# A change to a kernel

A Trainium2 kernel in raw Bass. Each change is traced through the code before it is run; then its result is given, and at the end why.

## The inputs

From the reference program:

~~~python
kernel_name = 'mk_gnn_resnorm_d4_gnn_r8_6d6cba'
~~~

The reference program's inputs, by name, type and shape:

~~~text
x: float32 [6250, 128]
src: int32 [106250]
dst: int32 [106250]
edge_attr_16: float32 [106250, 16]
edge_attr_4: float32 [106250, 4]
edge_attr_64: float32 [106250, 64]
node_vec1: float32 [6250, 1]
L0_gnn_Wl0: float32 [128, 256]
L0_gnn_bl0: float32 [256]
L0_gnn_Wr0: float32 [128, 256]
L0_gnn_g0: float32 [256]
L0_gnn_b0: float32 [256]
L0_gnn_Wl1: float32 [256, 256]
L0_gnn_bl1: float32 [256]
L0_gnn_Wr1: float32 [256, 256]
L0_gnn_g1: float32 [256]
L0_gnn_b1: float32 [256]
L0_gnn_Wp: float32 [256, 128]
L0_gnn_bp: float32 [128]
L2_gnn_W_sc0: float32 [32, 32]
L2_gnn_W_sc1: float32 [32, 32]
L2_gnn_W_l1_0: float32 [32, 32]
L2_gnn_W_l1_1: float32 [32, 32]
L2_gnn_W_fc1: float32 [64, 64]
L2_gnn_W_fc2: float32 [64, 128]
L2_gnn_W_l2_A0: float32 [32, 32]
L2_gnn_W_l2_B0: float32 [32, 32]
L2_gnn_W_l2_C1: float32 [32, 32]
L2_gnn_W_l2_D1: float32 [32, 32]
L2_gnn_W_l3_A: float32 [32, 1]
L2_gnn_W_l3_B: float32 [32, 1]
L3_gnn_W_ep: float32 [16, 16]
L3_gnn_b_ep: float32 [16]
L3_gnn_W_lin: float32 [128, 128]
L3_gnn_W_edge: float32 [16, 128]
L3_gnn_att_src: float32 [4, 32]
L3_gnn_att_dst: float32 [4, 32]
L3_gnn_att_edge: float32 [4, 32]
L3_gnn_bias: float32 [128]
L3_gnn_ln_g: float32 [128]
L3_gnn_ln_b: float32 [128]
~~~

## The kernel

This version passes the check below. Parts that the changes do not touch are left out, as marked.

~~~python
from contextlib import ExitStack
import numpy as np
import concourse.bass as bass
from concourse import mybir
F32 = mybir.dt.float32
I32 = mybir.dt.int32
BF16 = mybir.dt.bfloat16
ALU = mybir.AluOpType
ACT = mybir.ActivationFunctionType
AX_X = mybir.AxisListType.X
P = 128
N = 6250
E = 106250
D = 128
TILES = -(-N // P)
NP = TILES * P
# ... lines 17 to 23 left out
SLOTS = 2 * U
# ... lines 25 to 30 left out
HID = 256
# ... lines 32 to 36 left out
G = 7
GROUPS = TILES // G
XW = 132
HW = 136
HR = HW + D
# ... lines 42 to 45 left out
SPAN = 48
SIZES = (2, 7, 8, 10, 9, 13)
NG = len(SIZES)
# ... lines 49 to 65 left out
class Chain:
    def __init__(self, eng, sem, base=0, took=None):
        self.eng, self.sem, self.base, self.n, self.took = eng, sem, base, 0, took
    def put(self, ins):
        ins.then_inc(self.sem, 1)
        self.n += 1
    def sync(self):
        self.eng.wait_ge(self.sem, self.base + self.n)
        if self.took is not None:
            self.eng.sem_inc(self.took, 1)
    def __call__(self, ins):
        self.put(ins)
        self.sync()
def build(nc, a, out):
    ctx = ExitStack()
    def dram(name, shape, dt=F32):
        return nc.dram_tensor(name, shape, dt).ap()
    with ctx:
        def sb(name, shape, dt=F32, where=ctx):
            return where.enter_context(nc.sbuf_tensor(name, shape, dt))
        t = {
            "rc": dram("rc_tab", (NP,)),
            "h0": dram("h0_tab", (NP, HID)),
            "srt": dram("sorted_nodes", (NP, 4), I32),
            "edge": dram("edge_tab", (EBP * EF,)),
# ... lines 91 to 98 stand in the diff
            "dstS": sb("dstS", [P, EROWS]),
            "iota": sb("iota", [P, P]),
# ... lines 101 to 108 left out
            "stepT": sb("stepT", [1, EROWS // 4], I32),
            "rank": sb("rank_i", [P, TILES], I32),
            "sval": sb("sval", [P, TILES, 4], I32),
            "perm": sb("perm", [P, TILES], I32),
# ... lines 113 to 117 left out
            "span_at": sb("span_at", [P, 2, TILES], I32),
            "span_src": sb("span_src", [P, TILES, SPAN + 2 * NG + 2], I32),
            "tile_max": sb("tile_max", [1, TILES]),
            "turns": sb("turns", [1, 2, 8], I32),
            "spans": sb("spans", [1, 1], I32),
            "plan": sb("plan", [P, TILES]),
            "plan_q": sb("plan_q", [1, 4, 8]),
            "plan_i": sb("plan_i", [1, 2, 8], I32),
# ... lines 126 to 132 left out
def eights(eng, work):
    with eng.Fori(0, BODIES // 4) as i:
# ... lines 135 to 155 left out
def setup(nc, a, t, s):
    QUART = EROWS // 4
    with ExitStack() as ctx:
        def sb(name, shape, dt=F32):
            return ctx.enter_context(nc.sbuf_tensor(name, shape, dt))
        sem = Semaphores(nc, ctx, "su_")
# ... lines 162 to 185 left out
        first_in, edges_in = sem("first_in"), sem("edges_in")
        iotas, own = sem("iotas"), sem("own")
# ... lines 188 to 191 left out
        def _(sp):
            sp.dma_start(first_i[:], a["first"].partition_broadcast(P)).then_inc(first_in, 16)
            for n, name in enumerate(("src", "dst")):
                sp.dma_start(edge_i[:, n], a[name].rearrange("(c p k) -> p c k", p=P, k=P)).then_inc(edges_in, 16)
# ... lines 196 to 217 left out
        def _(dve):
# ... lines 219 to 233 left out
            dve.wait_ge(edges_in, 32)
# ... lines 235 to 258 left out
            do.put(dve.tensor_copy(s["sval"][:, :, 0], node_i[:]))
# ... lines 260 to 268 left out
class LayerNorm:
    def __init__(self, ctx, nc, new_sem, name):
        sb = lambda n, shape: ctx.enter_context(nc.sbuf_tensor(f"{name}_ln_{n}", shape, F32))
        sem = lambda n: new_sem(f"ln_{n}")
        self.stats, self.mv = sb("stats", [P, G, 6]), sb("mv", [P, G, 2])
        self.var, self.std, self.junk = sb("var", [P, G]), sb("std", [P, G]), sb("junk", [P, D])
        self.own, self.var_ready, self.std_ready = sem("own"), sem("var_ready"), sem("std_ready")
        self.free, self.ready, self.took = sem("free"), sem("ready"), sem("took")
# ... lines 277 to 282 left out
    def vector(self, dve, v, out, sumsq=False):
        with dve.Fori(0, GROUPS) as g:
            self.group(dve, g, v, out, sumsq)
    def group(self, dve, g, v, out, sumsq=False):
        per_group = 3 * G + 1 + G * sumsq
        do = Chain(dve, self.own, g * per_group)
        rows = [v[:, bass.ds(g * G + u, 1)].rearrange("p o d -> p (o d)") for u in range(G)]
        for u in range(G):
            do.put(dve.bn_stats(self.stats[:, u], rows[u]))
        do.sync()
        dve.sem_inc(self.took, 1)
        for u in range(G):
            do.put(dve.bn_aggr(self.mv[:, u], self.stats[:, u]))
        do.sync()
        dve.tensor_scalar(self.var[:], self.mv[:, :, 1], 1e-5, None, ALU.add).then_inc(self.var_ready, 1)
        dve.wait_ge(self.std_ready, g + 1)
        do(dve.reciprocal(self.var[:], self.std[:]))
        dve.wait_ge(self.free, g + 1)
        for u in range(G):
            do.put(dve.tensor_scalar(out(g, u)[:, 0:D], rows[u], self.mv[:, u, 0:1], self.var[:, u:u + 1],
                                     ALU.subtract, ALU.mult))
        do.sync()
        if sumsq:
            for u in range(G):
                do(dve.tensor_tensor_reduce(out=self.junk[:], in0=out(g, u)[:, 0:D], in1=out(g, u)[:, 0:D],
                                            scale=1.0, scalar=0.0, op0=ALU.mult, op1=ALU.add,
                                            accum_out=out(g, u)[:, D:D + 1]))
        dve.sem_inc(self.ready, 1)
        assert do.n == per_group
# ... lines 312 to 321 left out
def sage_first(nc, a, t, s):
    PRE = 4
    with ExitStack() as ctx:
        def sb(name, shape, dt=F32):
            return ctx.enter_context(nc.sbuf_tensor(f"s0_{name}", shape, dt))
        sem = Semaphores(nc, ctx, "s0_")
        ps = ctx.enter_context(nc.psum_tensor("s0_ps", [P, 8, 512], F32))
        agg = sb("agg", [P, TILES, P + 1])
        rows = sb("rows", [P, SLOTS, D])
# ... lines 331 to 362 left out
        h_psum, h_ready, w_psum, w_ready = sem("h_psum"), sem("h_ready"), sem("w_psum"), sem("w_ready")
# ... lines 364 to 374 left out
        def _(sp):
# ... lines 376 to 401 left out
            for u in range(G):
                sp.wait_ge(stored[u], 16 * GROUPS)
            sp.wait_ge(h0_out, 16 * GROUPS)
# ... lines 405 to 411 left out
        def _(pool):
            for n in range(STEPS):
                if n % 4 == 0 and n >= SLOTS:
                    pool.wait_ge(step_done, n + 4 + CREDIT - SLOTS)
                pool.indirect_dma_start(rows[:, n % SLOTS, :], None, a["x"],
                                        bass.IndirectOffsetOnAxis(ap=s["srcS"][:, n:n + 1], axis=0)).then_inc(gathered[n % SLOTS], 16)
        @block.scalar
        def _(act):
# ... lines 420 to 425 left out
            for k in range(BODIES):
                h, nxt = k % BUFS, (k + AHEAD) % BUFS
                act.wait_ge(h_psum, k + 1)
                act.activation(hT[:], ps[:, 5, 0:2 * P], ACT.Silu, scale=1.0 / 8).then_inc(h_ready, 1)
# ... lines 430 to 432 left out
                act.activation(wrow[:, h, :, 0:D], ps[:, 7, :].rearrange("p (n d) -> p n d", n=WB), ACT.Copy,
                               scale=SILU_NORM / 8).then_inc(w_ready, 1)
# ... lines 435 to 437 left out
                act.wait_ge(w_ready, k + 2)
# ... lines 439 to 456 left out
        def _(pe):
# ... lines 458 to 460 left out
            def steps(k, lo, hi):
                for u in range(lo, hi):
# ... lines 463 to 469 left out
                    pe.matmul(ps[:, u % 4, 0:P], rows[:, slot], onehot[:, u], start=True, stop=True).then_inc(step_done, 1)
            for k in range(BODIES):
                h, i = k % BUFS, k // BUFS
                pe.wait_ge(es_in[h], 16 * i + 16)
                pe.wait_ge(h_ready, k + 1)
# ... lines 475 to 482 left out
                pe.wait_ge(h_ready, k + 2)
                pe.wait_ge(w_ready, k + 1)
# ... lines 485 to 501 left out
            for n in range(TILES):
                if n >= 4:
                    pe.wait_ge(summed, n - 3)
                pe.matmul(ps[:, n % 4, 0:HID], agg[:, n, 0:P], wl[:], start=True, stop=True).then_inc(dense_ready, 1)
        @block.vector
        def _(dve):
            dve.memset(w1d[:], 0.0).then_inc(w1d_zero, 1)
            dve.memset(w2d[:], 0.0).then_inc(w1d_zero, 1)
            dve.memset(agg[:], 0.0).then_inc(agg_zero, 1)
            dve.sem_inc(h_ready, 1)
            dve.sem_inc(w_ready, 1)
# ... lines 513 to 536 left out
            def body(k, i, h, whole):
# ... lines 538 to 557 left out
                dve.tensor_copy(erow[:, h, :, 4:5], src8[:, bass.ds(k, 1)].rearrange("p o g -> p g o")).then_inc(src_ready, 1)
# ... lines 559 to 584 left out
def sage_second(nc, a, t, s):
    PAIRS = -(-TILES // 2)
    QUADS4 = -(-TILES // 4)
    with ExitStack() as ctx:
        def sb(name, shape, dt=F32):
            return ctx.enter_context(nc.sbuf_tensor(f"s1_{name}", shape, dt))
        sem = Semaphores(nc, ctx, "s1_")
        ps = ctx.enter_context(nc.psum_tensor("s1_ps", [P, 8, 512], F32))
        yT = sb("yT", [P, 2, NP])
        rcb = sb("rcb", [P, NP])
        agg = sb("agg", [P, 2, NP])
        rows = sb("rows", [P, SLOTS, 3 * HID], BF16)
# ... lines 597 to 611 left out
        bp = sb("bp", [1, D])
        bias = onehot[:, 0:2].rearrange("p u n -> p (u n)").bitcast(F32)
# ... lines 614 to 620 stand in the diff
        oh = sb("oh", [P, 4, P], BF16)
        cum = sb("cum", [P, 5, P], BF16)
# ... lines 623 to 628 left out
        rank = sb("rank", [P, TILES])
# ... lines 630 to 635 left out
        h_psum, h_ready, w_psum, w_ready = sem("h_psum"), sem("h_ready"), sem("w_psum"), sem("w_ready")
        hin_in = [sem(f"hin_in{u}_") for u in range(4)]
        own = sem("own")
# ... lines 639 to 646 left out
        deg_ready, dmax_ready, plan_ready, span_in = sem("deg_ready"), sem("dmax_ready"), sem("plan_ready"), sem("span_in")
        mean_ready, dense_ready, sum_ready, relu_ready = (sem("mean_ready"), sem("dense_ready"), sem("sum_ready"),
                                                          sem("relu_ready"))
# ... lines 650 to 656 stand in the diff
        half = lambda f: slice(f * P, (f + 1) * P)
        TURN = 2
        HIST = TURN + QUADS4 + 2
        CONST = TURN + PAIRS + 4
        OWN = CONST + 3
        PLACE = OWN + 1
# ... lines 663 to 669 stand in the diff
            sp.wait_ge(w1d_zero, 2)
            side_weights(sp, a, w1d, w2d, w_in)
# ... lines 672 to 675 left out
            sp.dma_start(s["sval"][:].bitcast(F32)[:, :, 3:4], a["attr"].rearrange("(t p) o -> p t o", p=P),
# ... lines 677 to 689 left out
            for n in range(G):
                sp.dma_start(xin[:, n], a["x"][n * P:(n + 1) * P, :]).then_inc(x_in[n], 16)
            sp.wait_ge(sorted_out, 16 * TILES)
            sp.dma_start(sback[:], t["srt"].rearrange("(t p) f -> p t f", p=P)).then_inc(sorted_in, 16)
            for n in range(G, TILES):
# ... lines 695 to 705 stand in the diff
        @block.gpsimd
        def _(pool):
            for n in range(STEPS):
                if n % 4 == 0 and n >= SLOTS:
                    pool.wait_ge(step_done, n + 4 + CREDIT - SLOTS)
                pool.indirect_dma_start(rows[:, n % SLOTS, :], None, t["ys"],
                                        bass.IndirectOffsetOnAxis(ap=s["srcS"][:, n:n + 1], axis=0)).then_inc(gathered[n % SLOTS], 16)
            pool.wait_ge(rank_ready, 1)
            pool.wait_ge(attr_in, 16)
            for n in range(TILES):
                pool.indirect_dma_start(t["srt"][:, :], bass.IndirectOffsetOnAxis(ap=s["rank"][:, n:n + 1], axis=0),
                                        s["sval"][:, n, :], None).then_inc(sorted_out, 16)
            pool.wait_ge(deg_ready, 1)
            pool.partition_all_reduce(dmax[:], s["sdeg"][:], P, bass.bass_isa.ReduceOp.max).then_inc(dmax_ready, 1)
            pool.wait_ge(plan_ready, 1)
# ... lines 721 to 726 stand in the diff
                h, nxt, j = k % BUFS, (k + AHEAD) % BUFS, k - TURN
                act.wait_ge(h_psum, k + 1)
                act.activation(hT[:], ps[:, 5, 0:2 * P], ACT.Silu, scale=1.0 / 8).then_inc(h_ready, 1)
# ... lines 730 to 732 left out
                act.activation(wrow[:, h, :, 0:D], ps[:, 7, :].rearrange("p (n d) -> p n d", n=WB), ACT.Copy,
                               scale=SILU_NORM / 8).then_inc(w_ready, 1)
                if 0 <= j < PAIRS:
                    wide = min(256, NP - 256 * j)
# ... lines 737 to 752 left out
                act.wait_ge(w_ready, k + 2)
# ... lines 754 to 767 left out
        def _(pe):
# ... lines 769 to 801 left out
            for k in range(BODIES):
                h, i = k % BUFS, k // BUFS
                pe.wait_ge(es_in[h], 16 * i + 16)
                pe.wait_ge(h_ready, k + 1)
                pe.matmul(ps[:, 5, 0:2 * P], w1d[:], es[:, h, 0:2 * P], start=True, stop=True).then_inc(h_psum, 1)
                steps(k, 0, 4)
                pe.wait_ge(h_ready, k + 2)
                pe.wait_ge(w_ready, k + 1)
# ... lines 810 to 866 left out
        def _(dve):
# ... lines 868 to 870 left out
            dve.memset(agg[:], 0.0).then_inc(agg_zero, 1)
            dve.sem_inc(h_ready, 1)
            dve.sem_inc(w_ready, 1)
# ... lines 874 to 942 left out
                    do.put(dve.tensor_copy(s["sval"][:, :, 1], ps[:, 4, P:P + TILES]))
                    do.put(dve.tensor_copy(s["sval"][:, :, 2], s["deg"][:]))
# ... lines 945 to 962 left out
                    do(dve.tensor_copy(s["rank"][:], rank[:]))
# ... lines 964 to 1024 left out
            def order():
                dve.wait_ge(sorted_in, 16)
                do.put(dve.tensor_copy(s["perm"][:], sback[:, :, 0]))
# ... lines 1028 to 1038 left out
            for n in range(TILES):
                dve.wait_ge(projected, n + 1)
                dve.wait_ge(x_in[n % G], 16 * (n // G + 1))
                do(dve.tensor_tensor(v[:, n], ps[:, n % G, 0:D], bias, ALU.add))
                dve.scalar_tensor_tensor(v[:, n], v[:, n], 0.0, xin[:, n % G], ALU.max, ALU.add).then_inc(staged, 1)
                if n == G:
# ... lines 1045 to 1051 stand in the diff
    do(dve.tensor_reduce(q[:, 0, 0:1], s["tile_max"][:], AX_X, ALU.max))
    do(dve.tensor_scalar(q[:, 0, 0:1], q[:, 0, 0:1], float(SPAN - 1), 1.0 / SPAN, ALU.add, ALU.mult))
    do(dve.tensor_scalar(q[:, 0, 0:1], q[:, 0, 0:1], 0.5 / SPAN - 0.5, magic, ALU.add, ALU.add))
    do(dve.tensor_scalar(q[:, 0, 0:1], q[:, 0, 0:1], -magic, 1.0, ALU.add, ALU.max))
    do(dve.tensor_copy(s["spans"][:], q[:, 0, 0:1]))
def plan_span(dve, do, s):
    q, qi, base = s["plan_q"], s["plan_i"], s["base"]
    do(dve.tensor_scalar(s["span_deg"][:], s["sdeg"][:], base[:], 0.0, ALU.subtract, ALU.max))
    do.put(dve.tensor_scalar(s["span_deg"][:], s["span_deg"][:], float(SPAN), None, ALU.min))
    do(dve.tensor_scalar(s["plan"][:], s["eptr"][:], base[:], float(EBP - SPAN), ALU.add, ALU.min))
    do.put(dve.tensor_copy(s["span_at"][:, 0], s["plan"][:]))
    do.put(dve.tensor_scalar(s["span_at"][:, 1], s["plan"][:], float(EF), None, ALU.mult))
# ... lines 1064 to 1067 left out
    do(dve.tensor_scalar(q[:, 0, 0:NG], q[:, 0, 0:NG], float(SPAN), 1.0, ALU.min, ALU.add))
# ... lines 1069 to 1078 left out
PLAN_OPS = 5 + NG + 6 + (NG - 1) + 4
def span_sources(pool, a, s, n):
    return pool.indirect_dma_start(s["span_src"][:, n, 0:SPAN], None, a["src"].rearrange("(e o) -> e o", o=1),
                                   bass.IndirectOffsetOnAxis(ap=s["span_at"][:, 0, n:n + 1], axis=0))
def span_edges(pool, t, s, into, n):
    return pool.indirect_dma_start(into, None, t["edge"].rearrange("(e o) -> e o", o=1),
                                   bass.IndirectOffsetOnAxis(ap=s["span_at"][:, 1, n:n + 1], axis=0))
# ... lines 1086 to 1088 left out
def turn_counts(eng, s):
    return [eng.value_load(s["turns"][0:1, 0, g:g + 1], min_val=1, max_val=SPAN // 2 + NG - 1) for g in range(NG)]
# ... lines 1091 to 1094 left out
def moebius(nc, a, t, s):
# ... lines 1096 to 1098 left out
    with ExitStack() as ctx:
        def sb(name, shape, dt=F32):
            return ctx.enter_context(nc.sbuf_tensor(f"mb_{name}", shape, dt))
        sem = Semaphores(nc, ctx, "mb_")
        xd = sb("xd", [P, TILES, XW])
        rows = sb("rows", [P, 2, TILES, XW])
# ... lines 1105 to 1127 left out
        RING = 4
        stage = rows[:].rearrange("p a t f -> p (a t f)")[:, 0:RING * G * FW].rearrange("p (u f) -> p u f", f=FW)
        halves = ((0, 4 * G), (4 * G, TILES))
        rdeg = sb("rdeg", [P, TILES])
        nodes_in = sem("nodes_in")
        arrived, go, src_ready, plan_own = sem("arrived"), sem("go"), sem("src_ready"), sem("plan_own")
# ... lines 1134 to 1141 left out
        scattered = [sem(f"scattered{n}") for n in range(RING)]
        took = sem("took")
# ... lines 1144 to 1148 left out
        own = sem("own")
        span_in = sem("span_in")
        per_span = [*idx_ready, gm_ready, copied_ready, multiplied, scaled_ready, folded, own]
        block = ctx.enter_context(nc.Block())
# ... lines 1153 to 1158 stand in the diff
            for d in range(3):
                sp.dma_start(m1[32 + d:P:3, 32 + 32 * d:64 + 32 * d], a["L2_gnn_W_l1_1"]).then_inc(w_in, 16)
                sp.dma_start(m1[32 + d:P:3, P + 32 + d:2 * P:3], a["L2_gnn_W_sc1"],
                             allow_slow_non_contiguous=True).then_inc(w_in, 16)
            with sp.Fori(0, span_count(sp, s)) as c:
                sp.wait_ge(arrived, 3 * c + 3)
                sp.sem_inc(took, 1)
                for x in per_span:
                    sp.sem_clear(x)
                sp.sem_inc(scaled_ready, 2 * NC)
                sp.sem_inc(go, 1)
# ... lines 1170 to 1178 stand in the diff
                        for r in range(2):
                            pool.wait_ge(idx_ready[r], b + 1)
                            pool.sem_inc(took, 1)
                            for g in range(p + 1):
                                pool.wait_ge(scaled_ready, b * (2 * NC) + (r * NC + CHUNKS_TO[g]))
                                pool.sem_inc(took, 1)
                                for n in range(PART[g].start, PART[g].stop):
                                    pool.indirect_dma_start(rows[:, r, n, :], None, t["x1"],
                                                            bass.IndirectOffsetOnAxis(ap=idx[:, r, n:n + 1], axis=0)
# ... lines 1188 to 1190 left out
                pool.sem_inc(took, 1)
                for n in range(TILES):
                    span_sources(pool, a, s, n).then_inc(span_in, 16)
                pool.wait_ge(span_in, c * (16 * TILES) + 16 * TILES)
                pool.sem_inc(src_ready, 1)
            for n in range(TILES):
                g, u = n // G, n % G
                if u == 0:
                    pool.wait_ge(row_ready, TILES if g + 1 == GROUPS else n + G)
                pool.indirect_dma_start(t["fx"][:, :], bass.IndirectOffsetOnAxis(ap=s["perm"][:, n:n + 1], axis=0),
                                        stage[:, g % RING * G + u, :], None).then_inc(scattered[g % RING], 16)
            for k in range(RING):
                pool.wait_ge(scattered[k], 16 * G * len(range(k, GROUPS, RING)))
        @block.scalar
        def _(act):
            with act.Fori(0, span_count(act, s)) as c:
                turns, before = turn_counts(act, s), turns_before(act, s)
                act.wait_ge(src_ready, c + 1)
                act.sem_inc(took, 1)
                for r in range(2):
                    act.copy(idx[:, r, :], s["span_src"][:, :, r]).then_inc(idx_ready[r], 1)
                for p, lo, hi in phases(turns):
                    with act.Fori(lo, hi) as b:
                        for r in range(2):
                            for k in range(CHUNKS_TO[p]):
                                g, lo_, hi_ = CHUNKS[k]
                                if lo_ == PART[g].start:
                                    act.wait_ge(gathered[r][g], (before[g] + b + 1) * (16 * SIZES[g]))
                                    act.sem_inc(took, 1)
                                if k >= 4:
                                    act.wait_ge(multiplied, b * (2 * NC) + (r * NC + k - 3))
                                    act.sem_inc(took, 1)
# ... lines 1223 to 1228 left out
                            act.sem_inc(took, 1)
                            for k in range(CHUNKS_TO[p]):
                                g, lo_, hi_ = CHUNKS[k]
                                if k >= 4:
                                    act.wait_ge(folded, b * (2 * NC) + (r * NC + k - 3))
                                    act.sem_inc(took, 1)
# ... lines 1235 to 1239 left out
                act.sem_inc(took, 1)
# ... lines 1241 to 1257 left out
            def normalise(g):
                act.wait_ge(ln_ready, g + 1)
                if g >= RING:
                    act.wait_ge(scattered[g % RING], 16 * G * (g // RING))
# ... lines 1262 to 1264 left out
            def features(g):
                for u in range(G):
# ... lines 1267 to 1269 left out
                    own = ps[:, 4 + u // 2, 2 * P * (u % 2):2 * P * (u % 2) + 2 * P]
                    act.activation(stage[:, g % RING * G + u, 0:D], own[:, 0:P], ACT.Copy, scale=wscale[:, n:n + 1])
                    act.copy(stage[:, g % RING * G + u, 2 * D:FW], own[:, P:2 * P]).then_inc(row_ready, 1)
            shrink(0)
            shrink(1)
            for g in range(GROUPS):
                act.wait_ge(var_ready, g + 1)
                act.activation(std[:, g % 2], var[:, g % 2], ACT.Sqrt).then_inc(std_ready, 1)
                if g + 2 < GROUPS:
# ... lines 1279 to 1282 left out
            features(GROUPS - 1)
        @block.tensor
        def _(pe):
            pe.wait_ge(w_in, 16 * 8)
            def turn(g):
                for u in range(G):
# ... lines 1289 to 1291 left out
                    last = pe.transpose(ps[:, 2 * (g % 2) + u // 4, P * (u % 4):P * (u % 4) + P],
                                        stage[:, g % RING * G + u, D:2 * D], s["ident"][:])
# ... lines 1294 to 1303 left out
            for g in range(GROUPS):
# ... lines 1305 to 1307 left out
        def _(dve):
            do = Chain(dve, q_own)
# ... lines 1310 to 1312 left out
            do(dve.tensor_scalar(s["srcS"][:], plain, float(FW), None, ALU.mult))
            do.put(dve.tensor_scalar(wscale[:], s["sattr"][:], 1.0 / 32.0 ** 0.5, None, ALU.mult))
# ... lines 1315 to 1321 stand in the diff
                at = {}
                def sums(c):
# ... lines 1324 to 1328 left out
                    dve.sem_inc(took, 1)
                    do.put(dve.tensor_reduce(q_[:, lo:hi], pu, AX_X, ALU.add))
                dve.wait_ge(folded, b * (2 * NC) + r * NC)
                dve.sem_inc(took, 1)
                for c in range(many):
# ... lines 1334 to 1336 left out
                    dve.sem_inc(took, 1)
                    if c >= 2:
                        do.sync()
                    do.put(dve.tensor_tensor(px, copied(c), xd[:, lo:hi, 0:D], ALU.mult))
# ... lines 1341 to 1351 left out
                xs2, y2 = rows[:, r, 0:T, D], xd[:, 0:T, D]
                do.put(dve.tensor_scalar(valid, s["span_deg"][:, 0:T], s["iota"][:, bass.ds(2 * b + r, 1)], None, ALU.is_gt))
# ... lines 1354 to 1392 left out
                for c in range(many):
                    g, lo, hi = CHUNKS[c]
                    dve.wait_ge(scaled_ready, b * (2 * NC) + (2 * NC + r * NC + (c + 1 if c + 1 < many else NC)))
                    dve.sem_inc(took, 1)
# ... lines 1397 to 1399 left out
            with dve.Fori(0, span_count(dve, s)) as c:
                turns, before = turn_counts(dve, s), turns_before(dve, s)
                for p, lo, hi in phases(turns):
                    with dve.Fori(lo, hi) as b:
                        do = Chain(dve, own, b * (2 * TURN_OPS))
                        for r in range(2):
                            turn(do, before, p, b, r)
                            assert do.n == (r + 1) * TURN_OPS - 3 * (NC - CHUNKS_TO[p]), do.n
                            if p + 1 < NG:
                                dve.sem_inc(own, 3 * (NC - CHUNKS_TO[p]))
# ... lines 1410 to 1416 left out
                dve.sem_inc(took, 1)
# ... lines 1418 to 1421 left out
            for n in range(TILES):
                dve.scalar_tensor_tensor(fold[:, n], xd[:, n, 0:D], cz[:, 0, n:n + 1], fold[:, n], ALU.mult, ALU.add).then_inc(moved, 1)
# ... lines 1424 to 1506 left out
def equivariant(nc, a, t, s):
    MC = 320
    with ExitStack() as ctx:
        def sb(name, shape, dt=F32):
            return ctx.enter_context(nc.sbuf_tensor(f"eq_{name}", shape, dt))
        sem = Semaphores(nc, ctx, "eq_")
# ... lines 1513 to 1515 left out
        acc = sb("acc", [P, TILES, MC])
# ... lines 1517 to 1529 left out
        ln = LayerNorm(ctx, nc, sem, "eq")
        xout = sb("xout", [P, G, D])
        x_in, w_zero, w_in = sem("x_in"), sem("w_zero"), sem("w_in")
        own = sem("own")
# ... lines 1534 to 1543 left out
        def _(sp):
            sp.sem_inc(ln.free, 1)
            sp.dma_start(attr[:].unsqueeze(2), a["attr"].rearrange("(t p) o -> p t o", p=P),
                         allow_slow_non_contiguous=True).then_inc(x_in, 16)
# ... lines 1548 to 1559 left out
            own = t["fx"].rearrange("(t p) f -> p t f", p=P)
            sp.dma_start(x2[:], own[:, :, D:2 * D]).then_inc(x_in, 16)
            sp.dma_start(sc[:], own[:, :, 2 * D:FW]).then_inc(x_in, 16)
            rows_out = t["h"].rearrange("(g u p) f -> g p u f", p=P, u=G)[:, :, :, HW:HR]
            with sp.Fori(0, GROUPS) as g:
                sp.wait_ge(ln.ready, g + 1)
                sp.dma_start(rows_out[bass.ds(g, 1)].rearrange("o p u f -> (o p) u f"), xout[:]).then_inc(stored, 16)
                sp.wait_ge(stored, 16 * g + 16)
                sp.sem_inc(ln.free, 1)
        @block.gpsimd
        def _(pool):
            features = t["fx"].rearrange("n f -> (n f)").rearrange("(e o) -> e o", o=1)
            for n in range(STEPS):
# ... lines 1573 to 1575 left out
                pool.indirect_dma_start(frow[:, n % SLOTS, :], None, features,
                                        bass.IndirectOffsetOnAxis(ap=s["srcS"][:, n:n + 1], axis=0)).then_inc(gathered[n % SLOTS], 16)
# ... lines 1578 to 1607 left out
        def _(pe):
# ... lines 1609 to 1618 left out
            def second(n):
# ... lines 1620 to 1622 left out
                for k in range(3):
                    rows = 64 if k == 2 else P
# ... lines 1625 to 1639 left out
        def _(dve):
# ... lines 1641 to 1694 left out
            dve.wait_ge(x_in, 48)
# ... lines 1696 to 1719 left out
            do(dve.tensor_scalar(k_[:], ang[:], float(1 / (2 * np.pi)), magic, ALU.mult, ALU.add))
# ... lines 1721 to 1723 left out
            mid = float(np.round((turn - hi) * 2 ** 20) / 2 ** 20)
# ... lines 1725 to 1728 left out
            pi = float(np.nextafter(np.float32(np.pi), np.float32(0)))
            do(dve.tensor_scalar(sn[:], rem[:], -pi, pi, ALU.max, ALU.min))
            dve.sem_inc(trig, 1)
            do(dve.tensor_scalar(rem[:], rem[:], float(np.pi / 2), None, ALU.add))
            do(dve.tensor_scalar(k_[:], rem[:], float(np.pi), -float(turn), ALU.is_gt, ALU.mult))
# ... lines 1734 to 1745 left out
            ln.vector(dve, x2, lambda g, u: xout[:, u])
def gat(nc, a, t, s, out):
# ... lines 1748 to 1750 left out
    with ExitStack() as ctx:
        def sb(name, shape, dt=F32):
            return ctx.enter_context(nc.sbuf_tensor(f"gt_{name}", shape, dt))
        sem = Semaphores(nc, ctx, "gt_")
# ... lines 1755 to 1763 stand in the diff
        bias, gain, shift = (sb(n, [P, D]) for n in ("bias", "gain", "shift"))
        idx = sb("idx", [P, 2, TILES], I32)
# ... lines 1766 to 1774 left out
        valid = sb("valid", [P, TILES])
        limit_ = sb("limit", [P, TILES])
# ... lines 1777 to 1783 stand in the diff
        planned, src_ready, span_in = sem("planned"), sem("src_ready"), sem("span_in")
        arrived, go, took = sem("arrived"), sem("go"), sem("took")
# ... lines 1786 to 1791 left out
                                                  for n in ("var_ready", "std_ready", "ln_ready", "normed"))
        block = ctx.enter_context(nc.Block())
# ... lines 1794 to 1800 stand in the diff
            for tile, name in ((bias, "bias"), (gain, "ln_g"), (shift, "ln_b")):
                sp.dma_start(tile[:], a["L3_gnn_" + name].partition_broadcast(P)).then_inc(w_in, 16)
            by_group = t["h"].rearrange("(g u p) f -> g p u f", p=P, u=G)[:, :, :, 0:HW]
# ... lines 1804 to 1809 stand in the diff
            with sp.Fori(0, span_count(sp, s)) as c:
                sp.wait_ge(arrived, 3 * c + 3)
                sp.sem_inc(took, 1)
                for x in (*per_span, *consumed[0], *consumed[1]):
                    sp.sem_clear(x)
                for r in range(2):
                    for g in range(NG):
                        sp.sem_inc(consumed[r][g], 1)
                sp.sem_inc(go, 1)
# ... lines 1819 to 1835 stand in the diff
                            pool.wait_ge(idx_ready[r], b + 1)
                            pool.sem_inc(took, 1)
                            for g in range(p + 1):
                                pool.wait_ge(consumed[r][g], b + 1)
                                pool.sem_inc(took, 1)
                                for n in range(PART[g].start, PART[g].stop):
                                    pool.indirect_dma_start(rows[:, r, n, :], None, flat,
                                                            bass.IndirectOffsetOnAxis(ap=idx[:, r, n:n + 1], axis=0)
                                                            ).then_inc(gathered[r][g], 16)
# ... lines 1845 to 1850 stand in the diff
                    pool.wait_ge(normed[1], n + G)
                pool.indirect_dma_start(out[:, :], bass.IndirectOffsetOnAxis(ap=s["perm"][0:real, n:n + 1], axis=0),
                                        acc[0:real, n, :], None).then_inc(scattered, 16)
            pool.wait_ge(scattered, 16 * TILES)
        @block.scalar
        def _(act):
            with act.Fori(0, span_count(act, s)) as c:
                act.wait_ge(src_ready, c + 1)
                act.sem_inc(took, 1)
                turns, before = turn_counts(act, s), turns_before(act, s)
                for r in range(2):
                    act.activation(idx[:, r, :], column(TILES, r, 4), ACT.Copy, scale=float(HR)).then_inc(idx_ready[r], 1)
                for p, lo, hi in phases(turns):
                    T = UPTO[p]
                    with act.Fori(lo, hi) as b:
                        for r in range(2):
                            for g in range(p + 1):
                                act.wait_ge(gathered[r][g], (before[g] + b + 1) * (16 * SIZES[g]))
                                act.sem_inc(took, 1)
                            act.activation(idx[:, r, 0:T],
                                           column(T, 2 * b + (2 + r), 4),
                                           ACT.Copy, scale=float(HR)).then_inc(idx_ready[r], 1)
                            act.wait_ge(below_ready, 2 * b + (r + 1))
                            act.sem_inc(took, 1)
# ... lines 1875 to 1877 left out
                act.sem_inc(took, 1)
# ... lines 1879 to 1885 left out
            def normalise(k, g):
                act.wait_ge(ln_ready[k], g + 1)
                for u in range(G):
                    act.activation(acc[:, g * G + u], acc[:, g * G + u], ACT.Identity, bias=less[:, k, u:u + 1],
                                   scale=std[:, k, u:u + 1]).then_inc(normed[k], 1)
            for g in range(GROUPS + 1):
                if g < GROUPS:
# ... lines 1893 to 1898 left out
        def _(pe):
            pe.wait_ge(x_in, 16)
            def project(n):
                pe.wait_ge(xt_ready, n + 1)
                if n >= 2:
                    pe.wait_ge(h_ready, n - 1)
                pe.matmul(ps[:, 2 + n % 2, 0:HW], xt[:, n % 2], wc[:], start=True, stop=True).then_inc(h_psum, 1)
            for n in range(TILES):
                if n >= 2:
                    pe.wait_ge(xt_ready, n - 1)
                pe.transpose(ps[:, n % 2, 0:P], x3[:, n], s["ident"][:]).then_inc(xt_psum, 1)
                if n == 1:
                    pe.wait_ge(w_ready, 1)
# ... lines 1912 to 1915 left out
        def _(dve):
# ... lines 1917 to 1924 stand in the diff
            dve.wait_ge(w_in, 16 * 6)
            do.put(dve.tensor_tensor(fold_w[:, 0], wc[:, 0:D], att[:, 0], ALU.mult))
            do(dve.tensor_tensor(fold_w[:, 1], wc[:, 0:D], att[:, 1], ALU.mult))
            do(dve.tensor_reduce(wc[:, D:HW], fold_w[:].rearrange("p n (h c) -> p (n h) c", c=cols), AX_X, ALU.add))
            dve.sem_inc(w_ready, 1)
            def project(n):
                dve.wait_ge(h_psum, n + 1)
                dve.tensor_copy(hrow[:, n], ps[:, 2 + n % 2, 0:HW]).then_inc(h_ready, 1)
# ... lines 1933 to 1940 left out
            do.put(dve.memset(acc[:], 0.0))
# ... lines 1942 to 1947 left out
            def turn(do, before, p, b, r):
# ... lines 1949 to 1952 left out
                adst = own_row[:, 0:T, D + heads:HW]
                valid4 = valid[:, 0:T].unsqueeze(2).broadcast_to(four)
                do.put(dve.tensor_scalar(valid[:, 0:T], s["span_deg"][:, 0:T], s["iota"][:, bass.ds(2 * b + r, 1)], None, ALU.is_gt))
                for g in range(p + 1):
                    dve.wait_ge(gathered[r][g], (before[g] + b + 1) * (16 * SIZES[g]))
                    dve.sem_inc(took, 1)
                do(dve.tensor_tensor(al, rows[:, r, 0:T, D:D + heads], aek, ALU.add))
# ... lines 1960 to 1970 left out
                dve.sem_inc(took, 1)
# ... lines 1972 to 1975 left out
                def add_up(c):
# ... lines 1977 to 1981 left out
                    do.put(dve.tensor_tensor(acc[:, lo:hi], acc[:, lo:hi],
                                             ps[:, 1 + c % 7, 0:(hi - lo) * D].rearrange("p (u d) -> p u d", d=D), ALU.add))
                for c in range(CHUNKS_TO[p]):
                    g, lo, hi = CHUNKS[c]
                    wide = [P, hi - lo, heads, cols]
                    mine = acc[:, lo:hi].rearrange(by_head, c=cols)
                    do.put(dve.tensor_tensor(mine, mine, ex[:, 0, lo:hi].unsqueeze(3).broadcast_to(wide), ALU.mult))
                    weighted = dve.tensor_tensor(ps[:, 1 + c % 7, 0:(hi - lo) * D].rearrange("p (u h c) -> p u h c", h=heads, c=cols),
                                                 rows[:, r, lo:hi, 0:D].rearrange(by_head, c=cols),
# ... lines 1991 to 2001 left out
                add_up(CHUNKS_TO[p] - 1)
# ... lines 2003 to 2009 stand in the diff
                    with dve.Fori(lo, hi) as b:
                        do = Chain(dve, turn_own, b * (2 * TURN_OPS))
                        for r in range(2):
                            turn(do, before, p, b, r)
                            pad = (r + 1) * TURN_OPS - do.n
                            assert pad == 3 * (len(CHUNKS) - CHUNKS_TO[p]) - (NG - 1 - p), pad
                            if pad:
                                dve.sem_inc(turn_own, pad)
                            do.n = (r + 1) * TURN_OPS
                do = Chain(dve, plan_own, c * (PLAN_OPS + 1))
                do(dve.tensor_scalar(s["base"][:], s["base"][:], float(SPAN), None, ALU.add))
                plan_span(dve, do, s)
                assert do.n == PLAN_OPS + 1, do.n
                dve.sem_inc(planned, 1)
                dve.sem_inc(arrived, 1)
                dve.wait_ge(go, c + 1)
                dve.sem_inc(took, 1)
            do = Chain(dve, end)
# ... lines 2028 to 2030 left out
            do.put(dve.tensor_tensor(loop[:], own_row[:, :, D:D + heads], own_row[:, :, D + heads:HW], ALU.add))
# ... lines 2032 to 2048 left out
            def spread(k, g):
                for u in range(G):
                    do.put(dve.bn_stats(stats[:, k, u], acc[:, g * G + u]))
# ... lines 2052 to 2061 left out
            def join(g):
                mine = slice(g * G, g * G + G)
                sums, h_own = acc[:, mine].rearrange(by_head, c=cols), own_row[:, mine, 0:D].rearrange(by_head, c=cols)
# ... lines 2065 to 2127 left out
~~~

## The check

Each version is built for the chip and then run in the instruction-level simulator with its race detector on. The run must end, and the outputs must be finite and agree with the reference within bounds. A version can fail by a data race, a semaphore race, a deadlock, NaN or inf, wrong values, a read of memory that it has not written, or a refusal by the build. The simulator fills memory that was never written with NaN and refuses most reads of bytes that still belong to an earlier tile.

## Change 1, to the kernel above

~~~diff
--- before.py
+++ after.py
@@ -91,8 +91,10 @@
             "w": dram("w_tab", (P, WTILES * WW)),
             "ys": dram("y_split", (NP, 3 * HID), BF16),
             "x1": dram("x1_tab", (NP, XW)),
+            "xs": dram("xs_tab", (NP, XW)),
             "fx": dram("fx_tab", (NP, FW)),
             "h": dram("h_tab", (NP, HR)),
+            "own": dram("own_tab", (NP, HR)),
         }
         s = {
             "srcS": sb("srcS", [P, EROWS], I32),
@@ -614,7 +616,8 @@
         xin = hin[:].rearrange("p a b -> p (a b)")[:, 0:G * D].rearrange("p (u d) -> p u d", d=D)
         v = agg[:, 0].rearrange("p (t d) -> p t d", d=D)
         ln = LayerNorm(ctx, nc, sem, "sage")
-        x1 = agg[:, 1, 0:G * XW].rearrange("p (u d) -> p u d", d=XW)
+        RING = 6
+        x1 = agg[:, 1, 0:RING * G * XW].rearrange("p (u d) -> p u d", d=XW)
         sback = sb("sback", [P, TILES, 4], I32)
         dmax = sb("dmax", [P, TILES])
         key = sb("key", [P, TILES])
@@ -650,7 +653,7 @@
         wps_ready, bias_psum, bias_ready, projected, staged = (sem("wps_ready"), sem("bias_psum"), sem("bias_ready"),
                                                                sem("projected"), sem("staged"))
         x_in = [sem(f"x_in{u}_") for u in range(G)]
-        x1_out = sem("x1_out")
+        x1_out, xs_out = sem("x1_out"), sem("xs_out")
         block = ctx.enter_context(nc.Block())
         N_SETUP = 16 * 10
         chunk = lambda c: slice(c * CH, (c + 1) * CH)
@@ -663,7 +666,7 @@
         PLACED = PLACE + 2 * QUADS4 + 1
         @block.sync
         def _(sp):
-            sp.sem_inc(ln.free, 1)
+            sp.sem_inc(ln.free, RING)
             for b in range(AHEAD):
                 n = BODIES + b
                 sp.dma_start(es[:, b], a["side64"][:, n * SIDE:(n + 1) * SIDE]).then_inc(es_in[b], 16)
@@ -695,11 +698,14 @@
                 sp.wait_ge(staged, n - G + 1)
                 sp.dma_start(xin[:, n % G], a["x"][n * P:(n + 1) * P, :]).then_inc(x_in[n % G], 16)
             rows_out = t["x1"].rearrange("(g u p) f -> g p u f", p=P, u=G)
-            with sp.Fori(0, GROUPS) as g:
+            for g in range(GROUPS):
                 sp.wait_ge(ln.ready, g + 1)
-                sp.dma_start(rows_out[bass.ds(g, 1)].rearrange("o p u f -> (o p) u f"), x1).then_inc(x1_out, 16)
-                sp.wait_ge(x1_out, 16 * g + 16)
-                sp.sem_inc(ln.free, 1)
+                sp.dma_start(rows_out[g], x1[:, g % RING * G:g % RING * G + G]).then_inc(x1_out, 16)
+                if g < GROUPS - RING:
+                    sp.wait_ge(x1_out, 16 * g + 16)
+                    sp.wait_ge(xs_out, 16 * G * (g + 1))
+                    sp.sem_inc(ln.free, 1)
+            sp.wait_ge(x1_out, 16 * GROUPS)
             for b in range(BUFS):
                 sp.wait_ge(es_in[b], 16 * len(range(b, BODIES + AHEAD, BUFS)))
                 sp.wait_ge(w_out[b], 16 * len(range(b, BODIES, BUFS)))
@@ -721,6 +727,13 @@
             for n in range(TILES):
                 span_sources(pool, a, s, n).then_inc(span_in, 16)
             pool.wait_ge(span_in, 16 * TILES)
+            for n in range(TILES):
+                g, u = n // G, n % G
+                if u == 0:
+                    pool.wait_ge(ln.ready, g + 1)
+                pool.indirect_dma_start(t["xs"][:, :], bass.IndirectOffsetOnAxis(ap=s["rank"][:, n:n + 1], axis=0),
+                                        x1[:, g % RING * G + u, :], None).then_inc(xs_out, 16)
+            pool.wait_ge(xs_out, 16 * TILES)
         @block.scalar
         def _(act):
             for k in range(BODIES):
@@ -1045,7 +1058,8 @@
                     plan()
             dve.memset(x1, 0.0).then_inc(staged, 1)
             dve.wait_ge(staged, TILES + 1)
-            ln.vector(dve, v, lambda g, u: x1[:, u], sumsq=True)
+            for k in range(GROUPS):
+                ln.group(dve, k, v, lambda g, u: x1[:, g % RING * G + u], sumsq=True)
 def count_spans(dve, do, s):
     q = s["plan_q"]
     magic = 1.5 * 2.0 ** 23
@@ -1153,6 +1167,7 @@
         @block.sync
         def _(sp):
             sp.sem_inc(scaled_ready, 2 * NC)
+            sp.dma_start(xd[:], t["xs"].rearrange("(t p) f -> p t f", p=P)).then_inc(nodes_in, 16)
             sp.wait_ge(w_zero, 1)
             sp.dma_start(m1[0:32, 0:32], a["L2_gnn_W_l1_0"]).then_inc(w_in, 16)
             sp.dma_start(m1[0:32, P:P + 32], a["L2_gnn_W_sc0"]).then_inc(w_in, 16)
@@ -1170,9 +1185,6 @@
         @block.gpsimd
         def _(pool):
             pool.sem_inc(src_ready, 1)
-            for n in range(TILES):
-                pool.indirect_dma_start(xd[:, n, :], None, t["x1"],
-                                        bass.IndirectOffsetOnAxis(ap=s["perm"][:, n:n + 1], axis=0)).then_inc(nodes_in, 16)
             with pool.Fori(0, span_count(pool, s)) as c:
                 for p, lo, hi in phases(turn_counts(pool, s)):
                     with pool.Fori(lo, hi) as b:
@@ -1315,7 +1327,7 @@
             do.put(dve.memset(fold[:], 0.0))
             do.put(dve.memset(cz[:], 0.0))
             do(dve.memset(n2[:], 0.0))
-            dve.wait_ge(nodes_in, 16 * TILES)
+            dve.wait_ge(nodes_in, 16)
             def turn(do, before, p, b, r):
                 T = UPTO[p]
                 many = CHUNKS_TO[p]
@@ -1755,9 +1767,8 @@
         ps = ctx.enter_context(nc.psum_tensor("gt_ps", [P, 8, 512], F32))
         acc = sb("acc", [P, TILES, D])
         rows = sb("rows", [P, 2, TILES, HW])
-        x3, hrow = acc, rows[:, 1]
         own_row = sb("own_row", [P, TILES, HR])
-        own_at, own_f = sb("own_at", [P, TILES], I32), sb("own_f", [P, TILES])
+        x3, hrow = own_row[:, :, HW:HR], own_row[:, :, 0:HW]
         edges_in = sb("edges_in", [P, TILES * SPAN + 64, EF])
         column = lambda T, k, f: edges_in[:, bass.ds(k, T * SPAN)].rearrange("p (t j) f -> p t j f", j=SPAN)[:, :, 0, f]
         wc = sb("wc", [P, HW])
@@ -1777,7 +1788,7 @@
         rdeg = sb("rdeg", [P, TILES])
         x_in, w_in, own = sem("x_in"), sem("w_in"), sem("own")
         xt_psum, xt_ready, h_psum, h_ready = sem("xt_psum"), sem("xt_ready"), sem("h_psum"), sem("h_ready")
-        w_ready, h_out, nodes_in = sem("w_ready"), sem("h_out"), sem("nodes_in")
+        w_ready, h_out, own_out, nodes_in = sem("w_ready"), sem("h_out"), sem("own_out"), sem("nodes_in")
         turn_own, plan_own, end = sem("turn_own"), sem("plan_own"), sem("end_own")
         below_ready, ex_ready = sem("below_ready"), sem("ex_ready")
         last_ready, last_back = sem("last_ready"), sem("last_back")
@@ -1794,7 +1805,7 @@
         H_OUT = 16 * GROUPS
         @block.sync
         def _(sp):
-            sp.dma_start(x3[:], t["h"].rearrange("(t p) f -> p t f", p=P)[:, :, HW:HR]).then_inc(x_in, 16)
+            sp.dma_start(x3, t["h"].rearrange("(t p) f -> p t f", p=P)[:, :, HW:HR]).then_inc(x_in, 16)
             sp.dma_start(wc[:, 0:D], a["L3_gnn_W_lin"]).then_inc(w_in, 16)
             for n, name in enumerate(("att_src", "att_dst")):
                 sp.dma_start(att[:, n], a["L3_gnn_" + name].rearrange("h c -> (h c)").partition_broadcast(P)).then_inc(w_in, 16)
@@ -1804,6 +1815,9 @@
             for g in range(GROUPS):
                 sp.wait_ge(h_ready, G * (g + 1))
                 sp.dma_start(by_group[g], hrow[:, g * G:(g + 1) * G]).then_inc(h_out, 16)
+            sp.wait_ge(h_out, H_OUT)
+            sp.wait_ge(own_out, 16 * TILES)
+            sp.dma_start(own_row[:], t["own"].rearrange("(t p) f -> p t f", p=P)).then_inc(nodes_in, 16)
             for r in range(2):
                 for g in range(NG):
                     sp.sem_inc(consumed[r][g], 1)
@@ -1819,17 +1833,20 @@
         @block.gpsimd
         def _(pool):
             flat = t["h"].rearrange("n f -> (n f)").rearrange("(e o) -> e o", o=1)
+            pool.wait_ge(planned, 1)
+            for n in range(TILES):
+                span_edges(pool, t, s, edges_in[:, n * SPAN:(n + 1) * SPAN].rearrange("p k f -> p (k f)"), n).then_inc(span_in, 16)
+            pool.wait_ge(x_in, 16)
+            for n in range(TILES):
+                if n % G == 0:
+                    pool.wait_ge(h_ready, n + G)
+                pool.indirect_dma_start(t["own"][:, :], bass.IndirectOffsetOnAxis(ap=s["rank"][:, n:n + 1], axis=0),
+                                        own_row[:, n, :], None).then_inc(own_out, 16)
             with pool.Fori(0, span_count(pool, s)) as c:
-                pool.wait_ge(planned, c + 1)
-                pool.sem_inc(took, 1)
-                for n in range(TILES):
-                    span_edges(pool, t, s, edges_in[:, n * SPAN:(n + 1) * SPAN].rearrange("p k f -> p (k f)"), n).then_inc(span_in, 16)
                 pool.wait_ge(span_in, c * (16 * TILES) + 16 * TILES)
                 pool.sem_inc(src_ready, 1)
                 pool.wait_ge(h_out, H_OUT)
-                for n in range(TILES):
-                    pool.indirect_dma_start(own_row[:, n, :], None, flat,
-                                            bass.IndirectOffsetOnAxis(ap=own_at[:, n:n + 1], axis=0)).then_inc(nodes_in, 16)
+                pool.sem_inc(took, 1)
                 for p, lo, hi in phases(turn_counts(pool, s)):
                     with pool.Fori(lo, hi) as b:
                         for r in range(2):
@@ -1845,6 +1862,10 @@
                 pool.sem_inc(arrived, 1)
                 pool.wait_ge(go, c + 1)
                 pool.sem_inc(took, 1)
+                pool.wait_ge(planned, c + 2)
+                pool.sem_inc(took, 1)
+                for n in range(TILES):
+                    span_edges(pool, t, s, edges_in[:, n * SPAN:(n + 1) * SPAN].rearrange("p k f -> p (k f)"), n).then_inc(span_in, 16)
             for n in range(TILES):
                 real = min(P, N - n * P)
                 if n % G == 0:
@@ -1917,8 +1938,6 @@
             do = Chain(dve, own)
             do.put(dve.memset(s["base"][:], 0.0))
             do(dve.memset(s["plan_q"][:], 0.0))
-            do(dve.tensor_copy(own_f[:], s["perm"][:]))
-            do(dve.tensor_scalar(own_at[:], own_f[:], float(HR), None, ALU.mult))
             plan_span(dve, do, s)
             dve.sem_inc(planned, 1)
             do.put(dve.memset(edges_in[:, TILES * SPAN:], 0.0))
@@ -2003,7 +2022,7 @@
                 do.sync()
             with dve.Fori(0, span_count(dve, s)) as c:
                 turns, before = turn_counts(dve, s), turns_before(dve, s)
-                dve.wait_ge(nodes_in, c * (16 * TILES) + 16 * TILES)
+                dve.wait_ge(nodes_in, 16)
                 dve.wait_ge(src_ready, c + 1)
                 dve.sem_inc(took, 1)
                 for p, lo, hi in phases(turns):
~~~

### Trace

**Step 1, the hunks in order.**
- Two DRAM tables are added: `xs` (NP, XW) and `own` (NP, HR).
- `sage_second`: `x1` becomes a view of RING * G = 42 rows of `agg[:, 1]`.
- Semaphore `xs_out` is added, and `ln.free` starts at RING.
- The sp store loop is unrolled. It stores from ring slot `g % RING` and returns credit only for `g < GROUPS - RING`, after waits on `x1_out` and `xs_out`.
- Pool gains 49 indirect scatters of `x1` rows into `xs` through `s["rank"]`.
- DVE calls `ln.group` unrolled with ring slots.
- `moebius`: `xd` is loaded by one sp DMA from `xs`; the Pool gathers go, and `nodes_in` now counts 16.
- `gat`: `x3` and `hrow` move into `own_row`; `own_at` and `own_f` go; `own_out` is added. Pool scatters `own_row` to `own`, and sp loads it back sorted. `span_edges` is issued before the Fori and again at each trip's end.

**Step 2, sizes.** TILES = ceil(6250/128) = 49, GROUPS = 7, NP = 6272. The ring takes 6 * 7 * 132 = 5544 fp32 of the 6272 in `agg[:, 1]`, so it fits. `v` lies in `agg[:, 0]`, so the two are disjoint. `dve.memset(x1, 0.0)` zeroes all 42 rows, and `wait_ge(staged, TILES + 1)` orders it, so columns 129 to 131 are written before any store. No new SBUF allocation appears.

**Step 3, `ln.free` and `ln.ready`.** Group g waits `free >= g + 1`. Groups 0 to 5 pass on the initial 6. Group 6 needs 7, and uses slot 0. sp gives one increment at g = 0, since GROUPS - RING = 1. The total is 7, so there is no starvation. `dve.sem_inc(self.ready, 1)` follows `do(...)` of the last `tensor_tensor_reduce`, which waits for completion, so `ready = g + 1` means the rows are in SBUF. Chain bases are k * 29 for k = 0 to 6, matching `per_group` = 21 + 1 + 7. Closed.

**Step 4, does each wait in the store loop name definite increments?** `x1_out`: at g = 0 sp issues one DMA, then waits 16 before issuing g = 1. Only one DMA can supply that count. The last wait is 16 * GROUPS, the full total. Both are definite.

`xs_out`: at g = 0 sp waits `16 * G * (g + 1)` = 112. Pool adds 16 per scatter. It issues n = 0..6 after `ln.ready >= 1`, and n = 7..13 after `ln.ready >= 2`. Between n = 6 and n = 7 Pool waits only on `ln.ready`, not on `xs_out`.

Can group 1 be issued before group 0 has landed? DVE group 1 needs `free >= 2`, and `free` starts at 6. DVE therefore runs through group 5 without sp. `ln.ready` may reach 6 while sp still stands at the 112 wait, so Pool may have 42 scatters in flight on one semaphore, giving up to 672 increments.

So 112 can be reached by six scatters of group 0 plus one of group 1, or by partial increments from many. The Trainium skill's page on DMA says that a DMA's engines finish independently, that completion is not FIFO for an issuing engine, and that two DMAs in flight on one semaphore can fill each other's count; it asks for one semaphore per in-flight slot. Here the wait is a middle value, not the final 784.

**Step 5, does another line close it?** The wait would be sound if Pool held group 1 until group 0 was done; no line does. `sp.wait_ge(x1_out, 16 * g + 16)` concerns sp's own store and says nothing of the scatters. The consequence is real: sp then gives `ln.free` = 7, and DVE group 6 writes `x1[:, 0:7]`, which a late scatter of group 0 may still be reading. The gap of five groups of DVE work makes stale data unlikely in time, but nothing orders it. Moebius handles the like case differently: `scattered[g % RING]` is one semaphore per ring slot. The finding stays open: a wait that different increments can meet.

**Step 6, the rest of `sage_second`.** Pool's last wait is `16 * TILES` = 784, the full count, so `xs` is complete at the block's end. The scatter index is `s["rank"]`, already read by the `srt` scatter after `rank_ready`. `plan()` runs at n == G, before the layer norm, so Pool's earlier `plan_ready` wait cannot deadlock with `ln.ready`.

**Step 7, moebius.** `xd` is loaded whole by one DMA with a [128, 49, 132] pattern; `nodes_in` reaches 16 and DVE waits 16. Scattering row r to position rank[r] gives the same rows as gathering through `perm`, since `rank` is the inverse of `perm`, so the order agrees. `xs` was finished by the 784 wait. Closed.

**Step 8, gat, the own rows.** sp fills `x3` (columns HW:HR of `own_row`) under `x_in`; DVE writes `hrow` (0:HW) under `h_ready`. Pool waits `x_in` 16 and `h_ready` n + 7, so every scattered row is complete in both parts. PE's transpose of x3[n] precedes h_ready n + 1. sp reloads `own_row` only after the full totals of `h_out` (112) and `own_out` (784), so neither the stores nor the scatters are overwritten under a read. DVE waits `nodes_in` 16, one DMA. Closed.

**Step 9, gat, `span_edges`.** Pool waits `planned` 1, issues 49, and each trip waits `c * 784 + 784`. Trip c + 1's DMAs are issued after trip c's wait, so totals are definite there. The refill follows `go`, which follows `arrived` 3c + 3, so readers of `edges_in` are done. DVE changes `span_at` only after `src_ready`, hence after `span_in`. A final refill after the last trip meets no later wait on `span_in`; the printed lines show no later reader of `edges_in`, though some of that tail is left out.

**Step 10, weighing.** The build finds legal operands, and every wait in the printed lines can be met. The fault met first is the wait for 112 on `xs_out`, which scatters of groups 1 to 5 can satisfy in place of group 0. With the detector on, a semaphore race is forecast in `sage_second`; a data race on ring slot 0 is its shadow, second in rank, and wrong values are remote.

Verdict before the run: it fails with a semaphore race (chance of passing: 12 in 100).

### Result

The version failed with a semaphore race.

~~~text
SemaphoreRace: SP (I-12669) waits for semaphore $187 s1_xs_out >= 112, which can be met by Pool (I-15852) (incremented it to 16), Pool (I-15855) (incremented it to 32), Pool (I-15858) (incremented it to 48), Pool (I-15861) (incremented it to 64), Pool (I-15864) (incremented it to 80), Pool (I-15867) (incremented it to 96), Pool (I-15870) (incremented it to 112) and also by Pool (I-15896) (incremented it to 240), Pool (I-15899) (incremented it to 256), Pool (I-15902) (incremented it to 272), Pool (I-15905) (incremented it to 288), Pool (I-15908) (incremented it to 304), Pool (I-15911) (incremented it to 320), Pool (I-15914) (incremented it to 336): on hardware the wait may pass after either.
~~~

## Trying a fix

Steps 4 and 5 found this. SP's wait is `xs_out >= 112`; increments 16 to 112 are group 0's seven scatters, and 240 to 336 are those of n = 14 to 20, group 2, issued without group 0 having landed. Each ring slot needs its own semaphore.

~~~diff
--- before.py
+++ after.py
@@ -654,5 +654,6 @@
                                                                sem("projected"), sem("staged"))
         x_in = [sem(f"x_in{u}_") for u in range(G)]
-        x1_out, xs_out = sem("x1_out"), sem("xs_out")
+        x1_out = sem("x1_out")
+        xs_out = [sem(f"xs_out{u}_") for u in range(RING)]
         block = ctx.enter_context(nc.Block())
         N_SETUP = 16 * 10
@@ -704,5 +705,5 @@
                 if g < GROUPS - RING:
                     sp.wait_ge(x1_out, 16 * g + 16)
-                    sp.wait_ge(xs_out, 16 * G * (g + 1))
+                    sp.wait_ge(xs_out[g % RING], 16 * G * (g // RING + 1))
                     sp.sem_inc(ln.free, 1)
             sp.wait_ge(x1_out, 16 * GROUPS)
@@ -733,6 +734,7 @@
                     pool.wait_ge(ln.ready, g + 1)
                 pool.indirect_dma_start(t["xs"][:, :], bass.IndirectOffsetOnAxis(ap=s["rank"][:, n:n + 1], axis=0),
-                                        x1[:, g % RING * G + u, :], None).then_inc(xs_out, 16)
-            pool.wait_ge(xs_out, 16 * TILES)
+                                        x1[:, g % RING * G + u, :], None).then_inc(xs_out[g % RING], 16)
+            for k in range(RING):
+                pool.wait_ge(xs_out[k], 16 * G * len(range(k, GROUPS, RING)))
         @block.scalar
         def _(act):
~~~

Slot 0 receives 112 from group 0; group 6 adds its 112 only after `ln.free` reaches 7, which follows SP's wait. Pool's closing totals are 224 for slot 0 and 112 for the other five, 784 in all. Five more semaphores are taken, likely within the 256 on the core, of which some are reserved. The main risk is a second fault in the rewritten `gat`, such as its last refill of `edges_in`, which no later wait on `span_in` covers. Chance of passing: 77 in 100.

The patched version passed the check.

The run confirms the split counts, and the patch cures the fault with no overlap or part of the change given up; the patched version was not run on a chip. "Each ring slot needs its own semaphore" is too strong: `g < GROUPS - RING` makes group 0's wait the only partial one, so slot 0 alone needs its own. The final `edges_in` refill still has no later wait on `span_in` in the printed lines; the pass does not prove it safe on its own.

## Why change 1 failed

The deciding rule: an increment that a wait does not count is safe if it is ordered after the wait, or after the increments counted. The scatters of groups 1 to 5 had neither order; group 6 has the first. Before the change, nothing scattered from `x1`, and SP gave `ln.free` only after its one outstanding store had reached `16 * g + 16`. A chip is exposed too: an early pass lets group 6 overwrite slot 0 while a group 0 scatter still reads it. Wrong data there was not run.

The trace in hindsight. Step 4 decided it: a partial count on one semaphore with up to 42 scatters in flight. Step 5 followed it to the overwrite of ring slot 0 and looked for a closing line. The counts of steps 2, 3 and 6 hold: 5544 of 6272 elements, 7 credits, 29 counts per group, 784 in all. The slot 0 data race named second was not what the failing run reported, and the patched version passed; it hangs on the same wait. Step 5's remark that stale data is unlikely in time is a guess. Step 9 left part of the tail open, since those lines are not printed; the pass reports no fault there but does not show what they do.

To carry over. When a store loop becomes a ring with several groups of DMAs in flight, check each wait for a partial count on a shared semaphore: unless later groups are held until the wait passes, or until the DMAs it counts are known to have landed, the group it counts needs a semaphore that they do not raise. One per ring slot gives that where a slot is reused only after the wait.
